# A change to a kernel

A Trainium2 kernel in raw Bass. Each change is traced through the code before it is run; then its result is given, and at the end why.

## The inputs

From the reference program:

~~~python
kernel_name = 'mk_seq_preln_d1_jaxref_r4_a7e169'
~~~

The reference program's inputs, by name, type and shape:

~~~text
L0_attn_x: float32 [4, 512, 512]
L0_attn_w_qkv: float32 [512, 1536]
L0_attn_w_out: float32 [512, 512]
L0_attn_ln_scale: float32 [32]
L0_attn_ln_bias: float32 [32]
L0_ffn_gate_weight: float32 [16, 512]
L0_ffn_expert_bias: float32 [16]
L0_ffn_gate_proj: float32 [16, 256, 512]
L0_ffn_up_proj: float32 [16, 256, 512]
L0_ffn_down_proj: float32 [16, 512, 256]
L0_ffn_shared_gate: float32 [256, 512]
L0_ffn_shared_up: float32 [256, 512]
L0_ffn_shared_down: float32 [512, 256]
~~~

## The kernel

This version passes the check below. Parts that the changes do not touch are left out, as marked.

~~~python
from contextlib import ExitStack
import numpy as np
import concourse.bass as bass
from concourse import mybir
F32 = mybir.dt.float32
F16 = mybir.dt.float16
I32 = mybir.dt.int32
ALU = mybir.AluOpType
ACT = mybir.ActivationFunctionType
AX_X = mybir.AxisListType.X
P = 128
B, N, E = 4, 512, 512
H, D = 16, 32
HG = P // D
NG = H // HG
T = B * N
MB = N // P
EC = E // P
NX, TOPK, NGR, GTOP = 16, 4, 4, 2
GSZ = NX // NGR
FF = 256
FC = FF // P
ROUTE_SCALE = 2.5
EPS = 1e-5
TB = T // P
RT = T * TOPK // P + NX
NT = TB + RT
WC = 32
XW = E + WC
XS, WS = 1024.0, 256.0
QS = 64.0
HMAX = 4096.0
NC6 = EC + FC
HC = NC6 // 2
PIECE = HC * E // 2
JB = T // P
NCOL = NX * JB
CH = NCOL // P
NEG = 1.0e30
class Tile:
    def __init__(self, r, lo):
        self.r, self.lo, self.par = r, lo, lo % 2
    def at(self, d=0):
        return self.lo + d if self.r is None else self.r * 2 + (self.lo + d)
    def plus(self, d):
        return Tile(self.r, self.lo + d)
    def uses(self, d=0):
        return self.lo // 2 + 1 + d if self.r is None else self.r + (self.lo // 2 + 1 + d)
    def is_(self, n):
        return self.r is None and self.lo == n
    def below(self, n):
        return self.r is None and self.lo < n
    def shared(self):
        return self.lo < TB
def tile_pairs(eng, lo, hi, step):
    with eng.Fori(0, (hi - lo) // 2) as r:
        step(Tile(r, lo))
        step(Tile(r, lo + 1))
def constants():
    c = {}
    inv = (1.0 / np.float32(10000.0) ** (np.arange(0, D, 2, dtype=np.float32) / np.float32(D))).astype(np.float32)
    t = np.arange(N, dtype=np.float32)[:, None] * inv[None, :]
    cos, sin = np.cos(t).astype(np.float32), np.sin(t).astype(np.float32)
    lay = lambda a: a.reshape(MB, P, D).transpose(1, 0, 2)
    c["rope_cos"] = lay(np.concatenate([cos, cos], 1))
    c["rope_sin"] = lay(np.concatenate([-sin, sin], 1))
    c["ident"] = np.eye(P)
    c["ident16"] = np.eye(P)
    i = np.arange(P)
    c["causal"] = i[:, None] <= i[None, :]
    c["before"] = i[:, None] < i[None, :]
    e = np.arange(NX)
    c["tie16"] = np.tile((e[None, :] < e[:, None]).reshape(1, NX * NX), (P, 1))
    g = np.arange(NGR)
    c["tie4"] = np.tile((g[None, :] < g[:, None]).reshape(1, NGR * NGR), (P, 1))
    c["iota"] = np.tile(np.arange(NCOL)[None, :], (P, 1))
    col = np.arange(NCOL).reshape(CH, P).T
    c["col_piece"] = col % JB
    c["col_onehot"] = (col // JB)[:, :, None] == e[None, None, :]
    c["col_id"] = np.repeat((col // JB + 1)[:, :, None], P, 2)
    c["token"] = np.arange(1, T + 1).reshape(TB, P).T
    c["free_row"] = (T + 1 + np.arange(P))[:, None]
    return {k: np.ascontiguousarray(v.reshape(P, -1).astype(np.float32)) for k, v in c.items()}
def build(nc, x, w_qkv, w_out, ln_scale, ln_bias, gate_w, expert_bias, w_experts, cst, out):
    ctx = ExitStack()
    with ctx:
        sb = lambda n, s, d=F32: ctx.enter_context(nc.sbuf_tensor(n, s, d))
        sem = lambda n: ctx.enter_context(nc.semaphore(n))
        x1_dram = nc.dram_tensor("x1_scratch", [TB, P, E], F32, kind="Internal").ap()
        xn_dram = nc.dram_tensor("xn_scratch", [T + P, XW], I32, kind="Internal").ap()
        w16_dram = nc.dram_tensor("w16_scratch", [(NX + 1) * P, 2, NC6, E], F16, kind="Internal").ap()
        EW = EC * 2 * FF
        arena = sb("arena", [P, (NX + 1) * EW])
        EARLY = 5
        SPLIT = 3
        stage = arena[:, EARLY * EW:EARLY * EW + 2 * HC * E].rearrange("p (j n) -> p j n", j=2)
        halves = arena[:, EARLY * EW + 2 * HC * E:EARLY * EW + 4 * HC * E].bitcast(F16).rearrange(
            "p (j h n) -> p j h n", j=2, h=2)
        top = [(EARLY + SPLIT) * EW]
        def over(shape):
            n = int(np.prod(shape))
            a = arena[:, top[0]:top[0] + n]
            top[0] += n
            assert top[0] <= (NX + 1) * EW
            return a.rearrange("p (a b) -> p a b", a=shape[0]) if len(shape) == 2 else a
        gu = arena[:].bitcast(F16).rearrange("p (e h c n) -> p e h c n", e=NX + 1, h=2, c=EC)
        wqkv = over([EC, 3 * E])
        wout = over([EC, E])
        xnT = over([EC, N])
        q16, k16 = (over([NG, N]).bitcast(F16).rearrange("p g (h n) -> p h g n", h=2) for _ in range(2))
        s_sq = over([HG, N])
        xres = over([MB, E])
        C = {k: sb("c_" + k, [P, v.shape[1]]) for k, v in cst.items()}
        ident = C["ident"][:]
        ident16 = sb("ident16", [P, P], F16)
        ln_s, ln_b = sb("ln_s", [P, 1]), sb("ln_b", [P, 1])
        eps = sb("eps", [P, 1])
        ones = sb("ones", [P, P])
        gwT = sb("gwT", [P, EC, NX])
        ebias = sb("ebias", [P, NX])
        wrow = sb("wrow", [P, MB, WC])
        slot_tab = sb("slot_tab", [P, CH, P])
        seen = sb("seen", [P, MB + 1, NX])
        row_id = sb("row_id", [P, RT], I32)
        expert_id = sb("expert_id", [P, RT], I32)
        oh4 = sb("oh4", [P, MB * TOPK * NX])
        tmp4 = sb("tmp4", [P, MB])
        tile_hot = sb("tile_hot", [P, CH, RT])
        d16, d16i, d2 = sb("d16", [P, 2, NX]), sb("d16i", [P, 2, NX], I32), sb("d2", [P, 3, CH])
        free = sb("free", [P, RT])
        att = ExitStack()
        sa = lambda n, s, d=F32: att.enter_context(nc.sbuf_tensor(n, s, d))
        xin = sa("xin", [P, MB, E])
        vtok = sa("vtok", [P, MB, E])
        qkn = sa("qkn", [P, 2 * E])
        s_p4 = sa("s_p4", [P, 2, HG, N])
        t1, t2 = s_sq[:, 0:2, :].rearrange("p j n -> p (j n)"), s_sq[:, 2:4, :].rearrange("p j n -> p (j n)")
        xn2 = s_p4[:, 0]
        qk32 = s_p4[:, 1, 2:4, :]
        x2T = s_p4[:, 1, 0:2, :].rearrange("p j (c n) -> p j c n", c=EC)
        ra = sa("ra", [P, MB * TOPK, P], F16)
        rb = sa("rb", [P, MB * TOPK, NCOL], F16)
        cmp = rb[:].rearrange("p i n -> p (i n)").bitcast(F32)
        cmp1, cmp2 = cmp[:, 0:MB * NX * NX], cmp[:, MB * NX * NX:2 * MB * NX * NX]
        st = sa("st", [P, MB, 6])
        mv = sa("mv", [P, MB, 2])
        sd = sa("sd", [P, MB])
        logit = sa("logit", [P, MB * NX])
        first = sa("first", [P, 3, MB])
        hs = sa("hs", [P, 3, 2 * H])
        rec = qkn[:, 0:N]
        xn16 = vtok[:].rearrange("p m e -> p (m e)").bitcast(F16).rearrange("p (m h e) -> p m h e", m=MB, h=2)
        attT = xnT
        sc, bi, mb, rank, ws = (sa(n, [P, MB, NX]) for n in ("sc", "bi", "mb", "rank", "ws"))
        sel = sa("sel", [P, MB, NX])
        gp = sa("gp", [P, 8, MB * NGR * 2])
        ek = sa("ek", [P, MB, TOPK])
        ki = sa("ki", [P, 3, MB * TOPK], I32)
        kf = sa("kf", [P, 2, MB * TOPK])
        tok4 = sa("tok4", [P, MB])
        att.close()
        moe = ExitStack()
        sm = lambda n, s, d=F32: moe.enter_context(nc.sbuf_tensor(n, s, d))
        xg = sm("xg", [P, 2, XW], I32)
        x1r = sm("x1r", [P, 2, E])
        wd = sm("wd", [P, 2, 2, FC, E], F16)
        xgT = sm("xgT", [P, 2, 2 * EC, P], F16)
        sg = sm("sg", [P, 2, FF])
        hh = sm("hh", [P, 2, FF])
        h16 = sm("h16", [P, 2, 2, FF], F16)
        hsc = sm("hsc", [P, 2, 4])
        hT = sm("hT", [P, 2, 2 * FC, P], F16)
        yy = sm("yy", [P, 2, E])
        gidx = sm("gidx", [P, 2], I32)
        sidx = sm("sidx", [P, 2], I32)
        wr = sm("wr", [P, 2])
        moe.close()
        bank = [ctx.enter_context(nc.psum_tensor(f"bank{i}", [P, 512], F32)) for i in range(8)]
        quad = lambda bk: bk[:].rearrange("p (c n) -> p c n", c=4)
        oct16 = lambda bk: bk[:].bitcast(F16).rearrange("p (c n) -> p c n", c=8)
        consts_in, wqkv_in, wout_in, experts_in = map(sem, ("consts_in", "wqkv_in", "wout_in", "experts_in"))
        stage_in = [sem("stage_in0"), sem("stage_in1")]
        halves_out = [sem("halves_out0"), sem("halves_out1")]
        hi_done, lo_done, xhi_done, xn16_ready, up_used = map(sem, (
            "hi_done", "lo_done", "xhi_done", "xn16_ready", "up_used"))
        xin_in, xres_in, x1_out, xn2_out = map(sem, ("xin_in", "xres_in", "x1_out", "xn2_out"))
        memset_done = sem("memset_done")
        var1, std1, xn_ready = sem("var1"), sem("std1"), sem("xn_ready")
        xT_ps, xT_sb, qkv_ps = sem("xT_ps"), sem("xT_sb"), sem("qkv_ps")
        rope_parts, centred, squares, hvar, hstd, qkn_ready = map(sem, (
            "rope_parts", "centred", "squares", "hvar", "hstd", "qkn_ready"))
        v_sb, qkT_ps, qkT_sb = sem("v_sb"), sem("qkT_ps"), sem("qkT_sb")
        qk_lo, high_written, norm_known, logits_sb = map(sem, ("qk_lo", "high_written", "norm_known", "logits_sb"))
        p4_done = [sem("p4_done_even"), sem("p4_done_odd")]
        scores_ps, sq_done, p4_masked, pv_done, att_done = map(sem, (
            "scores_ps", "sq_done", "p4_masked", "pv_done", "att_done"))
        proj_ps, x1_ready, var2, std2, xn2_ready = map(sem, ("proj_ps", "x1_ready", "var2", "std2", "xn2_ready"))
        x2T_ps, x2T_sb, logits_ps, scores_sig, sel_ready, pos_ps, ab_ready, tab_ps = map(sem, (
            "x2T_ps", "x2T_sb", "logits_ps", "scores_sig", "sel_ready", "pos_ps", "ab_ready", "tab_ps"))
        count_ps, tiles_known, ids_ps, ids_ready = map(sem, (
            "count_ps", "tiles_known", "ids_ps", "ids_ready"))
        weights_ready, weights_out, zeros_out, weights_here = map(sem, (
            "weights_ready", "weights_out", "zeros_out", "weights_here"))
        numbers = sem("numbers")
        xg_in = [sem("xg_in0"), sem("xg_in1")]
        rows_in = [sem("rows_in0"), sem("rows_in1")]
        wd_in = [sem("wd_in0"), sem("wd_in1")]
        added = sem("added")
        gT_ps, gT_sb, gu_ps, silu_done, h_ready, hT_ps, hT_sb, y_ps, y_sb = map(sem, (
            "gT_ps", "gT_sb", "gu_ps", "silu_done", "h_ready", "hT_ps", "hT_sb", "y_ps", "y_sb"))
        x1r_in = [sem("x1r_in0"), sem("x1r_in1")]
        fin_out = [sem("fin_out0"), sem("fin_out1")]
        ident_in = sem("ident_in")
        NCST = len(cst) - 1 + 6
        block = ctx.enter_context(nc.Block())
        FIRST = 9
        def all_tiles(eng, step, routing):
            for t in range(FIRST):
                step(Tile(None, t))
                routing(t)
            tile_pairs(eng, FIRST, TB - 1, step)
            for t in range(TB - 1, TB + 3):
                step(Tile(None, t))
            tile_pairs(eng, TB + 3, NT - 1, step)
            step(Tile(None, NT - 1))
        @block.sync
        def _(sp):
            sp.dma_start(xin[:], x[0]).then_inc(xin_in, 16)
            sp.dma_start(C["ident"][:], cst["ident"]).then_inc(ident_in, 16)
            sp.dma_start(wqkv, w_qkv).then_inc(wqkv_in, 16)
            for k, v in cst.items():
                if k != "ident":
                    sp.dma_start(C[k][:], v).then_inc(consts_in, 16)
            for j in range(HG):
                if j < 2:
                    sp.dma_start(ln_s[64 * j:64 * j + 64, :], ln_scale[64 * j:64 * j + 64, :]).then_inc(consts_in, 16)
                else:
                    sp.dma_start(ln_b[64 * j - 128:64 * j - 64, :], ln_bias[64 * j - 128:64 * j - 64, :]).then_inc(consts_in, 16)
            sp.dma_start(gwT[:], gate_w).then_inc(consts_in, 16)
            sp.dma_start(ebias[:], expert_bias).then_inc(consts_in, 16)
            sp.dma_start(xres[:], x[0]).then_inc(xres_in, 16)
            sp.dma_start(wout, w_out).then_inc(wout_in, 16)
            sp.wait_ge(memset_done, 1)
            zeros = s_p4[:, 0, 0:2, :].rearrange("p j n -> p (j n)")
            sp.dma_start(xn_dram[T:T + P, :], zeros[:, 0:XW].bitcast(I32)).then_inc(weights_out, 16)
            sp.dma_start(out[T:T + P, :], zeros[:, 0:E]).then_inc(zeros_out, 16)
            def load_half(n):
                if n >= 2:
                    sp.wait_ge(lo_done, 2 * (n - 1))
                e, j = divmod(n, 2)
                sp.dma_start(stage[:, j], w_experts[e][:, j]).then_inc(stage_in[j], 16)
            def store_half(n):
                sp.wait_ge(lo_done, 2 * (n + 1))
                e, j = divmod(n, 2)
                sp.dma_start(w16_dram[e * P:e * P + P, :, HC * j:HC * j + HC, :].rearrange("p h c n -> p h (c n)"),
                             halves[:, j]).then_inc(halves_out[j], 16)
            def load_expert(e):
                sp.dma_start(gu[:, bass.ds(e, 1)].rearrange("p a h c n -> p (a h) (c n)"),
                             w16_dram[bass.ds(e * P, P), :, 0:EC, :].rearrange("p h c n -> p h (c n)")
                             ).then_inc(experts_in, 16)
            def store_weights(b):
                sp.wait_ge(weights_ready, b + 1)
                sp.dma_start(xn_dram[N * b:N * b + N, E:XW].rearrange("(m p) e -> p m e", p=P),
                             wrow[:].bitcast(I32)).then_inc(weights_out, 16)
            NH = 2 * (NX + 1)
            load_half(0)
            load_half(1)
            for b in range(B):
                sp.wait_ge(xT_ps, MB * (b + 1))
                sp.dma_start(xin[:], x[min(b + 1, B - 1)]).then_inc(xin_in, 16)
                for n in range(8 * b, 8 * b + 8):
                    store_half(n)
                    load_half(n + 2)
                if b == 2:
                    for j in range(2):
                        sp.wait_ge(halves_out[j], 16 * EARLY)
                    for e in range(EARLY):
                        load_expert(e)
                if b:
                    store_weights(b - 1)
                sp.wait_ge(x1_ready, MB * (b + 1))
                sp.dma_start(x1_dram[MB * b:MB * b + MB].rearrange("m p e -> p m e"), xres[:]).then_inc(x1_out, 16)
                sp.wait_ge(xn16_ready, b + 1)
                sp.dma_start(xn_dram[N * b:N * b + N, 0:E].rearrange("(m p) e -> p m e", p=P),
                             xn16.rearrange("p m h e -> p m (h e)").bitcast(I32)).then_inc(xn2_out, 16)
                if b + 1 < B:
                    sp.wait_ge(x1_out, 16 * (b + 1))
                    sp.dma_start(xres[:], x[b + 1]).then_inc(xres_in, 16)
            def load_rows(t):
                k = t.par
                if not t.below(2):
                    sp.wait_ge(gT_ps, t.at(-1))
                sp.dma_start(xg[:, k, 0:E], xn_dram[bass.ds(t.at() * P, P), 0:E]).then_inc(rows_in[k], 16)
            def load_residual(t):
                sp.dma_start(x1r[:, t.par], x1_dram[bass.ds(t.at(), 1)].rearrange("m p e -> p (m e)")
                             ).then_inc(x1r_in[t.par], 16)
            def store_result(t):
                sp.wait_ge(y_sb, t.at(1))
                sp.dma_start(out[bass.ds(t.at() * P, P), :], yy[:, t.par]).then_inc(fin_out[t.par], 16)
            def load_down(t):
                k = t.par
                if not t.below(2):
                    sp.wait_ge(y_ps, t.at(-1))
                e = 0 if t.shared() else sp.value_load(expert_id[0:1, bass.ds(t.at(-TB), 1)], min_val=0, max_val=NX)
                sp.dma_start(wd[:, k].rearrange("p h c n -> p h (c n)"),
                             w16_dram[bass.ds(e * P, P), :, EC:NC6, :].rearrange("p h c n -> p h (c n)")
                             ).then_inc(wd_in[k], 16)
            def shared_step(t):
                if t.r is not None or t.lo < TB - 2:
                    load_rows(t.plus(2))
                if not t.below(3):
                    store_result(t.plus(-3))
                    load_residual(t.plus(-1))
            def shared_and_expert(t):
                shared_step(t)
                load_expert(t.at(EARLY - 1))
            sp.wait_ge(proj_ps, MB * B)
            sp.wait_ge(xT_sb, MB * (B + 1))
            sp.wait_ge(x1_out, 16 * B)
            sp.wait_ge(xn2_out, 16 * B)
            for t in range(2):
                load_rows(Tile(None, t))
                load_down(Tile(None, t))
                load_residual(Tile(None, t))
            for n in range(NH - 2, NH):
                store_half(n)
            shared_step(Tile(None, 0))
            for j in range(2):
                sp.wait_ge(halves_out[j], 16 * (NX + 1))
            LATE = NX + 1 - EARLY
            for t in (1, 2):
                shared_and_expert(Tile(None, t))
            tile_pairs(sp, 3, 1 + LATE, shared_and_expert)
            store_weights(B - 1)
            for t in range(1 + LATE, TB + 1):
                shared_step(Tile(None, t))
            sp.wait_ge(ids_ready, 1)
            load_down(Tile(None, TB))
            store_result(Tile(None, TB - 2))
            load_down(Tile(None, TB + 1))
            store_result(Tile(None, TB - 1))
            tile_pairs(sp, TB + 2, NT, load_down)
        @block.tensor
        def _(pe):
            pe.wait_ge(ident_in, 16)
            def transposed_rows(b, src, ready, m, done, copied):
                pe.wait_ge(ready, b * MB + (m + 1))
                if m >= 2:
                    pe.wait_ge(copied, b * MB + (m - 1))
                for c in range(EC):
                    mm = pe.transpose(quad(bank[4 + m % 2])[:, c], src[:, m, c * P:c * P + P], ident)
                mm.then_inc(done, 1)
            def qkv(b, m):
                pe.wait_ge(xT_sb, b * MB + (m + 1))
                for w in range(3):
                    if m:
                        pe.wait_ge(*((rope_parts, b * MB + m) if w < 2 else (v_sb, b * MB + m)))
                    for c in range(EC):
                        mm = pe.matmul(bank[w][:], xnT[:, c, m * P:m * P + P], wqkv[:, c, w * E:w * E + E],
                                       start=(c == 0), stop=(c == EC - 1))
                    mm.then_inc(qkv_ps, 1)
            def qk_transposes(b, m):
                pe.wait_ge(qkn_ready, b * MB + (m + 1))
                if m:
                    pe.wait_ge(qkT_sb, b * (2 * MB) + 2 * m)
                for w in range(2):
                    for g in range(NG):
                        mm = pe.transpose(quad(bank[6 + w])[:, g], qkn[:, w * E + g * P:w * E + g * P + P], ident)
                    mm.then_inc(qkT_ps, 1)
            def logits(b, m):
                pe.wait_ge(x2T_sb, b * MB + (m + 1))
                for c in range(EC):
                    mm = pe.matmul(bank[3][:, m * NX:m * NX + NX], x2T[:, m % 2, c, :], gwT[:, c, :],
                                   start=(c == 0), stop=(c == EC - 1))
                if m == MB - 1:
                    mm.then_inc(logits_ps, 1)
            def places(b, bk=bank[4]):
                pe.wait_ge(sel_ready, b + 1)
                for m in range(MB):
                    o = bk[:, m * NX:m * NX + NX]
                    pe.matmul(o, C["before"][:], sel[:, m, :], start=True, stop=False)
                    mm = pe.matmul(o, ones[:], seen[:, m, :], start=False, stop=True)
                mm.then_inc(pos_ps, 1)
            def table(b, bk=bank[5]):
                pe.wait_ge(ab_ready, b + 1)
                for h in range(CH):
                    for i in range(MB * TOPK):
                        mm = pe.matmul(bk[:, h * P:h * P + P], rb[:, i, h * P:h * P + P], ra[:, i, :],
                                       start=(i == 0), stop=(i == MB * TOPK - 1))
                mm.then_inc(tab_ps, 1)
            def sequence(b, before):
                if before is not None:
                    pe.wait_ge(x1_ready, b * MB)
                pe.wait_ge(wqkv_in, 16)
                pe.wait_ge(consts_in, 16 * NCST)
                pe.wait_ge(memset_done, 1)
                for m in range(MB):
                    qkv(b, m)
                    if m:
                        qk_transposes(b, m - 1)
                    if before is not None and m == 2:
                        pe.wait_ge(xT_sb, b * MB + MB)
                        for k in range(2):
                            transposed_rows(before, xn2, xn2_ready, k, x2T_ps, x2T_sb)
                if before is not None:
                    logits(before, 0)
                    for m in range(2, MB):
                        transposed_rows(before, xn2, xn2_ready, m, x2T_ps, x2T_sb)
                        logits(before, m - 1)
                    logits(before, MB - 1)
                qk_transposes(b, MB - 1)
                pe.wait_ge(qk_lo, b * (2 * MB) + 2 * MB)
                pe.wait_ge(v_sb, b * MB + MB)
                for i in range(NG * MB + 1):
                    if i < NG * MB:
                        g, kb = divmod(i, MB)
                        order = [(n, j) for n in range(3) for j in range(HG)]
                        for n, j in order:
                            if i and n == 0:
                                pe.wait_ge(sq_done, b * (NG * MB * HG) + (HG * (i - 1) + j + 1))
                            if i == 0 and n == 0 and j == 3 and before is not None:
                                pe.wait_ge(logits_sb, b)
                            r, kh, qh = slice(D * j, D * j + D), n // 2, n % 2
                            mm = pe.matmul(bank[j][:, 0:N - P * kb], k16[r, kh, g, P * kb:P * kb + P],
                                           q16[r, qh, g, P * kb:N], start=(n == 0), stop=(n == 2))
                            if n == 2:
                                mm.then_inc(scores_ps, 1)
# ... lines 428 to 454 left out
                for m in range(MB):
                    if m == 1 and before is not None:
                        pe.wait_ge(x1_ready, b * MB + 1)
                    transposed_rows(b + 1, xin, xn_ready, m, xT_ps, xT_sb)
            for m in range(MB):
                transposed_rows(0, xin, xn_ready, m, xT_ps, xT_sb)
            sequence(0, None)
            with pe.Fori(0, B - 1) as r:
# ... lines 463 to 469 left out
            def gather_T(t):
                k = t.par
                if t.shared():
                    pe.wait_ge(rows_in[k], t.uses() * 16)
                else:
                    pe.wait_ge(xg_in[k], t.plus(-TB).uses() * 16)
                if not t.below(2):
                    pe.wait_ge(gT_sb, t.at(-1))
                for c in range(2 * EC):
                    mm = pe.transpose(oct16(bank[k])[:, c], xg[:, k, 0:E].bitcast(F16)[:, c * P:c * P + P], ident16[:])
                mm.then_inc(gT_ps, 1)
            def gate_up(t, e, chunks):
                k = t.par
                for c in chunks:
                    for xh, wh in ((0, 0), (0, 1), (1, 0)):
                        w = gu[:, 0, wh, c, :] if e is None else gu[:, bass.ds(e, 1), wh, c, :]
                        mm = pe.matmul(bank[2 + k][:], xgT[:, k, xh * EC + c, :], w,
                                       start=(c == 0 and xh + wh == 0), stop=(c == EC - 1 and xh == 1))
                return mm
            def hidden_T(t):
                k = t.par
                pe.wait_ge(h_ready, t.at(1))
                if not t.below(1):
                    pe.wait_ge(hT_sb, t.at())
                for c in range(2 * FC):
                    mm = pe.transpose(oct16(bank[4])[:, c], h16[:, k, c // FC, (c % FC) * P:(c % FC) * P + P], ident16[:])
                mm.then_inc(hT_ps, 1)
            def down(t):
                k = t.par
                pe.wait_ge(hT_sb, t.at(1))
                pe.wait_ge(wd_in[k], 16 if t.shared() else t.plus(-TB).uses(1) * 16)
                if not t.below(2):
                    pe.wait_ge(y_sb, t.at(-1))
                for c in range(FC):
                    for hh_, wh in ((0, 0), (0, 1), (1, 0)):
                        mm = pe.matmul(bank[5 + k][:], hT[:, k, hh_ * FC + c, :], wd[:, k, wh, c, :],
                                       start=(c == 0 and hh_ + wh == 0), stop=(c == FC - 1 and hh_ == 1))
                mm.then_inc(y_ps, 1)
            def step(t):
                e = None if t.shared() else pe.value_load(expert_id[0:1, bass.ds(t.at(-TB), 1)], min_val=0, max_val=NX)
                if t.is_(TB):
                    pe.wait_ge(experts_in, 16 * (NX + 1))
                pe.wait_ge(gT_sb, t.at(1))
                if not t.below(2):
                    pe.wait_ge(h_ready, t.at(-1))
                gate_up(t, e, range(EC - 1))
# ... lines 516 to 545 left out
        def _(act):
            act.wait_ge(memset_done, 1)
            def split_hi(j, q, n):
                a = slice(q * PIECE, q * PIECE + PIECE)
                act.activation(halves[:, j, 0, a], stage[:, j, a], ACT.Copy, scale=WS).then_inc(high_written, 1)
                act.wait_ge(high_written, n)
                act.activation(stage[:, j, a], stage[:, j, a], ACT.Copy, scale=WS).then_inc(hi_done, 1)
            def split_next(b, i):
                j, q = i // 2 % 2, i % 2
                if q == 0:
                    act.wait_ge(stage_in[j], b * (16 * MB) + 16 * (i // 4 + 1))
                    if i >= 4 or not isinstance(b, int):
                        act.wait_ge(halves_out[j], b * (16 * MB) + 16 * (i // 4))
                split_hi(j, q, b * (NG * MB) + (i + 1))
            def copy_rows(b, m):
                act.wait_ge(x2T_ps, b * MB + (m + 1))
                act.activation(x2T[:, m % 2], quad(bank[4 + m % 2]), ACT.Copy).then_inc(x2T_sb, 1)
            def copy_logits(b):
                act.wait_ge(logits_ps, b + 1)
                act.activation(logit[:], bank[3][:, 0:MB * NX], ACT.Copy).then_inc(logits_sb, 1)
            def gate_scores(b):
                act.wait_ge(logits_sb, b + 1)
                act.activation(sc[:].rearrange("p m e -> p (m e)"), logit[:], ACT.Sigmoid).then_inc(scores_sig, 1)
            def qkT(b, m):
                for w, dst in enumerate((q16, k16)):
                    act.wait_ge(qkT_ps, b * (2 * MB) + (2 * m + w + 1))
                    act.activation(dst[:, 0, :, m * P:m * P + P], quad(bank[6 + w]), ACT.Identity,
                                   bias=ln_b[:, 0:1], scale=ln_s[:, 0:1])
                    if m or not isinstance(b, int):
                        act.wait_ge(qk_lo, b * (2 * MB) + (2 * m + w - 1))
                    act.activation(qk32[:, w, :].rearrange("p (c n) -> p c n", c=4), quad(bank[6 + w]), ACT.Identity,
                                   bias=ln_b[:, 0:1], scale=ln_s[:, 0:1]).then_inc(qkT_sb, 1)
            def deviation(n):
                act.wait_ge(var1, n)
                act.activation(first[:, 0, :], mv[:, :, 1], ACT.Sqrt, bias=eps[:, 0:1]).then_inc(std1, 1)
            def first_norm(n):
                act.wait_ge(norm_known, n)
                for m in range(MB):
                    act.activation(xin[:, m, :], xin[:, m, :], ACT.Identity, bias=first[:, 2, m:m + 1],
                                   scale=first[:, 1, m:m + 1]).then_inc(xn_ready, 1)
            def copy_first(b, m):
                act.wait_ge(xT_ps, b * MB + (m + 1))
                act.activation(xnT[:, :, m * P:m * P + P], quad(bank[4 + m % 2]), ACT.Copy).then_inc(xT_sb, 1)
            def sequence(b, before):
                for m in range(MB):
                    act.wait_ge(qkv_ps, b * (3 * MB) + (3 * m + 3))
                    if m == 0 and before is not None:
                        act.wait_ge(xn2_out, b * 16)
                    act.activation(vtok[:, m, :], bank[2][:], ACT.Copy).then_inc(v_sb, 1)
                    if m:
                        qkT(b, m - 1)
                    if before is not None and m == MB - 1:
                        copy_rows(before, 0)
                        copy_rows(before, 1)
                    act.wait_ge(centred, b * MB + (m + 1))
                    act.activation(t2, t1, ACT.Square).then_inc(squares, 1)
                    act.wait_ge(hvar, b * MB + (m + 1))
                    act.activation(hs[:, 1, :], hs[:, 0, :], ACT.Sqrt, bias=eps[:, 0:1], scale=1.0 / D).then_inc(hstd, 1)
                if before is not None:
                    copy_rows(before, 2)
                    copy_rows(before, 3)
                qkT(b, MB - 1)
                if before is not None:
                    copy_logits(before)
                def fourth(i, j):
                    act.wait_ge(sq_done, b * (NG * MB * HG) + (HG * i + j + 1))
                    if i >= 2:
                        act.wait_ge(pv_done, b * (NG * MB) + (i - 1))
                    w = N - P * (i % MB)
                    act.activation(s_p4[:, i % 2, j, 0:w], s_sq[:, j, 0:w], ACT.Square).then_inc(p4_done[1], 1)
                for i in range(NG * MB):
                    kb = i % MB
                    for j in range(HG):
                        act.wait_ge(scores_ps, b * (NG * MB * HG) + (HG * i + j + 1))
                        if i:
                            act.wait_ge(p4_done[j % 2], b * (NG * MB * 2) + (2 * i - 1 + j // 2))
                        act.activation(s_sq[:, j, 0:N - P * kb], bank[j][:, 0:N - P * kb], ACT.Square,
                                       scale=1.0 / (QS * QS)).then_inc(sq_done, 1)
                        if j == 2:
                            fourth(i, 1)
                    fourth(i, 3)
                    if i == 0 and before is not None:
                        gate_scores(before)
                    split_next(b, i)
                    if i == 13:
                        deviation(b + 2)
                    if i == 14:
                        first_norm(b + 2)
                copy_first(b + 1, 0)
                copy_first(b + 1, 1)
                act.wait_ge(var2, b + 1)
                act.activation(sd[:], mv[:, :, 1], ACT.Sqrt, bias=eps[:, 0:1]).then_inc(std2, 1)
                copy_first(b + 1, 2)
                copy_first(b + 1, 3)
                for m in range(MB):
                    act.wait_ge(xn2_ready, b * MB + (m + 1))
                    act.activation(xn16[:, m, 0, :], xn2[:, m, :], ACT.Copy, scale=XS).then_inc(xhi_done, 1)
            deviation(1)
            first_norm(1)
            for m in range(MB):
                copy_first(0, m)
            act.wait_ge(consts_in, 16 * NCST)
            sequence(0, None)
            with act.Fori(0, B - 1) as r:
                sequence(r + 1, r)
            for m in range(MB):
                copy_rows(B - 1, m)
            copy_logits(B - 1)
            gate_scores(B - 1)
            for i in range(4):
                split_next(B, i)
            def copy_hidden(t):
                k = t.par
                act.wait_ge(hT_ps, t.at(1))
                if not t.below(2):
                    act.wait_ge(y_ps, t.at(-1))
                act.activation(hT[:, k], oct16(bank[4])[:, 0:2 * FC], ACT.Copy).then_inc(hT_sb, 1)
            def copy_T(t):
                k = t.par
                act.wait_ge(gT_ps, t.at(1))
                if not t.below(2):
                    act.wait_ge(gu_ps, t.at(-1))
                act.activation(xgT[:, k], oct16(bank[k]), ACT.Copy).then_inc(gT_sb, 1)
            def step(t):
                k = t.par
                if not t.is_(0):
                    copy_hidden(t.plus(-1))
                act.wait_ge(gu_ps, t.at(1))
                if not t.below(2):
                    act.wait_ge(up_used, t.at(-1))
                act.activation(sg[:, k], bank[2 + k][:, 0:FF], ACT.Silu, scale=1.0 / (XS * WS)).then_inc(silu_done, 1)
                if not t.is_(NT - 1):
                    copy_T(t.plus(1))
            copy_T(Tile(None, 0))
            all_tiles(act, step, lambda t: None)
            copy_hidden(Tile(None, NT - 1))
        @block.gpsimd
        def _(pool):
            pool.memset(eps[:], EPS)
            pool.memset(ones[:], 1.0)
            pool.memset(seen[:, 0, :], 0.0)
            pool.memset(slot_tab[:], 0.0)
            pool.memset(wrow[:], 0.0)
            pool.memset(s_p4[:, 0, 0:2, :], 0.0)
            pool.drain()
            pool.memset(tile_hot[:], 0.0).then_inc(memset_done, 1)
            pool.wait_ge(consts_in, 16 * NCST)
            def sequence(b):
                for i in range(NG * MB):
                    for j in range(HG):
                        pool.wait_ge(p4_done[j % 2], b * (NG * MB * 2) + (2 * i + j // 2 + 1))
                        d = s_p4[:, i % 2, j, 0:P]
                        pool.tensor_tensor(d, d, C["causal"][:], ALU.mult).then_inc(p4_masked, 1)
                    split_lo(b, i)
            def split_lo(b, i):
                j, q = i // 2 % 2, i % 2
                a = slice(q * PIECE, q * PIECE + PIECE)
                pool.wait_ge(hi_done, b * (NG * MB) + (i + 1))
                pool.tensor_tensor(halves[:, j, 1, a], stage[:, j, a], halves[:, j, 0, a], ALU.subtract
                                   ).then_inc(lo_done, 1)
            sequence(0)
            with pool.Fori(0, B - 1) as r:
                sequence(r + 1)
            for i in range(4):
                split_lo(B, i)
            def weight(t):
                k = t.par
                pool.wait_ge(gT_ps, t.at(1))
                pool.wait_ge(h_ready, t.at(-1))
                e = pool.value_load(expert_id[0:1, bass.ds(t.at(-TB), 1)], min_val=0, max_val=NX)
                pool.tensor_copy(wr[:, k:k + 1], xg[:, k, E:XW].bitcast(F32)[:, bass.ds(e, 1)]
                                 ).then_inc(weights_here, 1)
            def gather_numbers(t, again=False):
                if not t.below(TB + 2):
                    pool.wait_ge(xg_in[t.par], t.plus(-TB).uses(0 if again else -1) * 16)
                pool.tensor_copy(gidx[:, t.par:t.par + 1], row_id[:, bass.ds(t.at(-TB), 1)]).then_inc(numbers, 1)
            def scatter_numbers(t):
                pool.tensor_copy(sidx[:, t.par:t.par + 1], row_id[:, bass.ds(t.at(-TB), 1)]).then_inc(numbers, 1)
            def gather(t):
                k = t.par
                pool.indirect_dma_start(out=xg[:, k], out_offset=None, in_=xn_dram,
                                        in_offset=bass.IndirectOffsetOnAxis(ap=gidx[:, k:k + 1], axis=0)
                                        ).then_inc(xg_in[k], 16)
            def scatter(t):
                k = t.par
                pool.indirect_dma_start(out=out, out_offset=bass.IndirectOffsetOnAxis(ap=sidx[:, k:k + 1], axis=0),
                                        in_=yy[:, k], in_offset=None, compute_op=ALU.add).then_inc(added, 16)
            def weight_and_rows(t):
                weight(t.plus(-2))
                pool.wait_ge(weights_here, t.at(-1 - TB))
                pool.wait_ge(numbers, t.at(-1 - TB) * 2 if not t.below(TB + 4) else t.at(2 - TB))
                if t.is_(NT - 1):
                    gather_numbers(t.plus(-1), again=True)
                else:
                    gather_numbers(t.plus(1))
                gather(t)
            def step(t):
                weight_and_rows(t)
                pool.wait_ge(y_sb, t.at(-3))
                pool.wait_ge(added, t.at(-4 - TB) * 16)
                scatter_numbers(t.plus(-3))
                scatter(t.plus(-4))
            pool.wait_ge(ids_ready, 1)
            gather_numbers(Tile(None, TB))
            pool.wait_ge(xn2_out, 16 * B)
            pool.wait_ge(weights_out, 16 * (B + 1))
            pool.wait_ge(gT_ps, TB - 1)
            pool.wait_ge(numbers, 1)
            gather_numbers(Tile(None, TB + 1))
            gather(Tile(None, TB))
            pool.wait_ge(gT_ps, TB)
            pool.wait_ge(numbers, 2)
            scatter_numbers(Tile(None, TB))
            gather(Tile(None, TB + 1))
            gather_numbers(Tile(None, TB + 2))
            for t in range(TB + 2, TB + 4):
                weight_and_rows(Tile(None, t))
            for k in range(2):
                pool.wait_ge(fin_out[k], 16 * TB // 2)
            pool.wait_ge(zeros_out, 16)
            t = Tile(None, TB + 4)
            weight_and_rows(t)
            pool.wait_ge(y_sb, t.at(-3))
            scatter_numbers(t.plus(-3))
            scatter(t.plus(-4))
            step(Tile(None, TB + 5))
            tile_pairs(pool, TB + 6, NT - 2, step)
            step(Tile(None, NT - 2))
            step(Tile(None, NT - 1))
            for t in range(NT, NT + 4):
                t = Tile(None, t)
                if t.below(NT + 2):
                    weight(t.plus(-2))
                pool.wait_ge(y_sb, t.at(-3))
                pool.wait_ge(added, t.at(-4 - TB) * 16)
                pool.wait_ge(numbers, RT + t.at(-2 - TB))
                if t.below(NT + 3):
                    scatter_numbers(t.plus(-3))
                else:
# ... lines 785 to 788 left out
        def _(dve):
            heads = lambda a: a.rearrange("p (h d) -> p h d", d=D)
            per_head = lambda a: a.unsqueeze(2).to_broadcast([P, 2 * H, D])
            def norm_stats(m, src, last):
                dve.bn_stats(st[:, m, :], src[:, m, :])
                if last is not None:
                    dve.drain()
                    for k in range(MB):
                        i = dve.bn_aggr(mv[:, k, :], st[:, k, :])
                    i.then_inc(last, 1)
            def normed(dst, src, ready):
                dve.reciprocal(sd[:], sd[:])
                dve.drain()
                for m in range(MB):
                    dve.tensor_scalar(dst[:, m, :], src[:, m, :], mv[:, m, 0:1], sd[:, m:m + 1],
                                      ALU.subtract, ALU.mult).then_inc(ready, 1)
# ... lines 805 to 810 left out
            def compare(val, n):
                q = "p (m e f) -> p m e f"
                c1 = cmp1[:, 0:MB * n * n].rearrange(q, m=MB, e=n)
                c2 = cmp2[:, 0:MB * n * n].rearrange(q, m=MB, e=n)
                f = val.unsqueeze(2).to_broadcast([P, MB, n, n])
                e = val.unsqueeze(3).to_broadcast([P, MB, n, n])
                dve.tensor_tensor(c1, f, e, ALU.is_gt)
                dve.tensor_tensor(c2, f, e, ALU.is_equal)
                dve.drain()
            def ranks(dst, n, tie):
                q = "p (m e f) -> p m e f"
                c1 = cmp1[:, 0:MB * n * n].rearrange(q, m=MB, e=n)
                c2 = cmp2[:, 0:MB * n * n].rearrange(q, m=MB, e=n)
                dve.tensor_tensor(c2, c2, tie.rearrange("p (e f) -> p e f", e=n).unsqueeze(1).to_broadcast(
                    [P, MB, n, n]), ALU.mult)
                dve.drain()
                dve.tensor_tensor(c1, c1, c2, ALU.add)
                dve.drain()
                dve.tensor_reduce(dst, c1, AX_X, ALU.add)
                dve.drain()
            def group_sums(b):
                dve.tensor_copy(tok4[:], C["token"][:, bass.ds(b * MB, MB)])
                dve.wait_ge(scores_sig, b + 1)
                dve.tensor_tensor(bi[:], sc[:], ebias[:].unsqueeze(1).to_broadcast([P, MB, NX]), ALU.add)
# ... lines 835 to 849 left out
            def group_choice():
                gs = gp[:, 6, 0:n1].rearrange("p (m g) -> p m g", m=MB)
                compare(gs, NGR)
                ranks(gp[:, 7, 0:n1].rearrange("p (m g) -> p m g", m=MB), NGR, C["tie4"][:])
                dve.tensor_scalar(gp[:, 5, 0:n1], gp[:, 7, 0:n1], float(GTOP), None, ALU.is_lt)
                dve.drain()
                dve.tensor_scalar(gp[:, 4, 0:n1], gp[:, 5, 0:n1], NEG, -NEG, ALU.mult, ALU.add)
                dve.tensor_tensor(groups(mb[:]), groups(bi[:]), member(gp[:, 5, 0:n1]), ALU.mult)
                dve.drain()
                dve.tensor_tensor(groups(mb[:]), groups(mb[:]), member(gp[:, 4, 0:n1]), ALU.add)
                dve.drain()
            def expert_choice():
                ranks(rank[:], NX, C["tie16"][:])
                dve.tensor_scalar(sel[:], rank[:], float(TOPK), None, ALU.is_lt)
                dve.drain()
                for m in range(MB):
                    i = dve.tensor_tensor(seen[:, m + 1, :], seen[:, m, :], sel[:, m, :], ALU.add)
                    if m == MB - 1:
                        i.then_inc(sel_ready, 1)
                    dve.drain()
# ... lines 870 to 886 left out
            def chosen(dst, val):
                c1 = cmp1[:, 0:MB * TOPK * NX].rearrange("p (m k e) -> p m k e", m=MB, k=TOPK)
                dve.tensor_tensor(c1, oh, val, ALU.mult)
                dve.drain()
                dve.tensor_reduce(dst, c1, AX_X, ALU.add)
                dve.drain()
            def choice_values():
                chosen(ek[:], C["iota"][:, 0:NX].unsqueeze(1).unsqueeze(1).to_broadcast([P, MB, TOPK, NX]))
# ... lines 895 to 910 left out
            def place_rows(m):
                for i in range(m * TOPK, m * TOPK + TOPK):
                    dve.tensor_scalar(ra[:, i, :], C["iota"][:, 0:P], kf[:, 0, i:i + 1], None, ALU.is_equal)
                    k = dve.tensor_scalar(rb[:, i, :], C["iota"][:], kf[:, 1, i:i + 1], tok4[:, i // TOPK:i // TOPK + 1],
                                          ALU.is_equal, ALU.mult)
                if m == MB - 1:
                    k.then_inc(ab_ready, 1)
            def add_table(b, bk=bank[5]):
                dve.wait_ge(tab_ps, b + 1)
                dve.tensor_tensor(slot_tab[:].rearrange("p h r -> p (h r)"), slot_tab[:].rearrange("p h r -> p (h r)"),
                                  bk[:, 0:NCOL], ALU.add)
            def first_norm_stats(n):
                dve.wait_ge(xin_in, n * 16)
                for m in range(MB):
                    norm_stats(m, xin, var1 if m == MB - 1 else None)
            def first_norm(n):
                dve.wait_ge(std1, n)
                dve.reciprocal(first[:, 1, :], first[:, 0, :])
                dve.drain()
                dve.scalar_tensor_tensor(out=first[:, 2, :], in0=mv[:, :, 0], scalar=-1.0, in1=first[:, 1, :],
                                         op0=ALU.mult, op1=ALU.mult).then_inc(norm_known, 1)
            def finish(b, g):
                dve.wait_ge(pv_done, b * (NG * MB) + (g * MB + MB))
                dve.reciprocal(rec, bank[7][:])
                dve.drain()
                dve.tensor_tensor(attT[:, g, :], bank[6][:], rec, ALU.mult).then_inc(att_done, 1)
            def split_qk(b, m):
                for w, dst in enumerate((q16, k16)):
                    dve.wait_ge(qkT_sb, b * (2 * MB) + (2 * m + w + 1))
                    dve.tensor_tensor(dst[:, 1, :, m * P:m * P + P], qk32[:, w, :].rearrange("p (c n) -> p c n", c=4),
                                      dst[:, 0, :, m * P:m * P + P], ALU.subtract).then_inc(qk_lo, 1)
            def sequence(b, before):
# ... lines 943 to 1016 left out
                for m in range(MB):
                    dve.wait_ge(xhi_done, b * MB + (m + 1))
                    i = dve.scalar_tensor_tensor(out=xn16[:, m, 1, :], in0=xn2[:, m, :], scalar=XS, in1=xn16[:, m, 0, :],
                                                 op0=ALU.mult, op1=ALU.subtract)
                i.then_inc(xn16_ready, 1)
            first_norm_stats(1)
            first_norm(1)
# ... lines 1024 to 1069 left out
            def find_rows():
                dve.wait_ge(ids_ps, 1)
                dve.tensor_scalar(free[:], bank[7][:, 0:RT], 0.0, C["free_row"][:, 0:1], ALU.is_equal, ALU.mult)
                dve.drain()
                dve.scalar_tensor_tensor(out=free[:], in0=bank[7][:, 0:RT], scalar=-1.0, in1=free[:],
                                         op0=ALU.add, op1=ALU.add)
                dve.tensor_copy(expert_id[:], bank[7][:, RT:2 * RT])
                dve.drain()
                dve.tensor_copy(row_id[:], free[:]).then_inc(ids_ready, 1)
# ... lines 1079 to 1099 left out
            def hidden(t):
                k = t.par
                h, mx = hh[:, k], hsc[:, k, 0:1]
                dve.wait_ge(silu_done, t.at(1))
# ... lines 1104 to 1116 left out
                dve.drain()
                if not t.below(2):
                    dve.wait_ge(hT_ps, t.at(-1))
                dve.tensor_scalar(h16[:, k, 0], h, hsc[:, k, 2:3], None, ALU.mult)
# ... lines 1121 to 1123 left out
            def output(t):
                k = t.par
                if t.shared():
                    dve.wait_ge(x1r_in[k], t.uses() * 16)
                    if not t.below(2):
                        dve.wait_ge(fin_out[k], t.uses(-1) * 16)
                    dve.wait_ge(y_ps, t.at(1))
                    dve.scalar_tensor_tensor(out=yy[:, k], in0=bank[5 + k][:], scalar=hsc[:, k, 3:4], in1=x1r[:, k],
                                             op0=ALU.mult, op1=ALU.add).then_inc(y_sb, 1)
                    return
                if t.below(TB + 2):
                    dve.wait_ge(fin_out[k], 16 * TB // 2)
                else:
# ... lines 1137 to 1139 left out
            def step(t):
                hidden(t)
                if not t.is_(0):
                    output(t.plus(-1))
            all_tiles(dve, step, routing)
            output(Tile(None, NT - 1))
def kernel(**inputs):
# ... lines 1147 to 1153 left out
    gu = np.concatenate([gate, up], 1).transpose(0, 2, 1).reshape(NX + 1, EC, P, 2 * FF)
    dn = down.transpose(0, 2, 1).reshape(NX + 1, FC, P, E)
    chunks = np.concatenate([gu, dn], 1).transpose(0, 2, 1, 3)
    arrays = {
# ... lines 1158 to 1160 left out
        "ln_scale": put(np.tile(a["attn_ln_scale"], HG)[:, None]),
        "ln_bias": put(np.tile(a["attn_ln_bias"], HG)[:, None]),
        "gate_w": put(a["ffn_gate_weight"].T.reshape(EC, P, NX).transpose(1, 0, 2)),
        "expert_bias": put(np.tile(a["ffn_expert_bias"][None, :], (P, 1))),
# ... lines 1165 to 1168 left out
    dram = lambda n, v: nc.dram_tensor(n, v.shape, F32, kind="ExternalInput").ap()
    aps = {k: dram(k, v) for k, v in arrays.items()}
    cst = {k: dram("const_" + k, v) for k, v in consts.items()}
    out = nc.dram_tensor("out", (T + P, E), F32, kind="ExternalOutput").ap()
# ... lines 1173 to 1177 left out
~~~

## The check

Each version is built for the chip and then run in the instruction-level simulator with its race detector on. The run must end, and the outputs must be finite and agree with the reference within bounds. A version can fail by a data race, a semaphore race, a deadlock, NaN or inf, wrong values, a read of memory that it has not written, or a refusal by the build. The simulator fills memory that was never written with NaN and refuses most reads of bytes that still belong to an earlier tile.

## Change 1, to the kernel above

~~~diff
--- before.py
+++ after.py
@@ -162,6 +162,7 @@
         moe = ExitStack()
         sm = lambda n, s, d=F32: moe.enter_context(nc.sbuf_tensor(n, s, d))
         xg = sm("xg", [P, 2, XW], I32)
+        hT = sm("hT", [P, 2, 2 * FC, P], F16)
         x1r = sm("x1r", [P, 2, E])
         wd = sm("wd", [P, 2, 2, FC, E], F16)
         xgT = sm("xgT", [P, 2, 2 * EC, P], F16)
@@ -169,7 +170,6 @@
         hh = sm("hh", [P, 2, FF])
         h16 = sm("h16", [P, 2, 2, FF], F16)
         hsc = sm("hsc", [P, 2, 4])
-        hT = sm("hT", [P, 2, 2 * FC, P], F16)
         yy = sm("yy", [P, 2, E])
         gidx = sm("gidx", [P, 2], I32)
         sidx = sm("sidx", [P, 2], I32)
@@ -262,6 +262,11 @@
                 sp.wait_ge(weights_ready, b + 1)
                 sp.dma_start(xn_dram[N * b:N * b + N, E:XW].rearrange("(m p) e -> p m e", p=P),
                              wrow[:].bitcast(I32)).then_inc(weights_out, 16)
+            def load_rows(t):
+                k = t.par
+                if not t.below(2):
+                    sp.wait_ge(gT_ps, t.at(-1))
+                sp.dma_start(xg[:, k, 0:E], xn_dram[bass.ds(t.at() * P, P), 0:E]).then_inc(rows_in[k], 16)
             NH = 2 * (NX + 1)
             load_half(0)
             load_half(1)
@@ -280,17 +285,17 @@
                     store_weights(b - 1)
                 sp.wait_ge(x1_ready, MB * (b + 1))
                 sp.dma_start(x1_dram[MB * b:MB * b + MB].rearrange("m p e -> p m e"), xres[:]).then_inc(x1_out, 16)
+                if b == B - 1:
+                    sp.wait_ge(xT_ps, MB * (B + 1))
+                    sp.wait_ge(xn2_out, 16)
+                    for t in range(2):
+                        load_rows(Tile(None, t))
                 sp.wait_ge(xn16_ready, b + 1)
                 sp.dma_start(xn_dram[N * b:N * b + N, 0:E].rearrange("(m p) e -> p m e", p=P),
                              xn16.rearrange("p m h e -> p m (h e)").bitcast(I32)).then_inc(xn2_out, 16)
                 if b + 1 < B:
                     sp.wait_ge(x1_out, 16 * (b + 1))
                     sp.dma_start(xres[:], x[b + 1]).then_inc(xres_in, 16)
-            def load_rows(t):
-                k = t.par
-                if not t.below(2):
-                    sp.wait_ge(gT_ps, t.at(-1))
-                sp.dma_start(xg[:, k, 0:E], xn_dram[bass.ds(t.at() * P, P), 0:E]).then_inc(rows_in[k], 16)
             def load_residual(t):
                 sp.dma_start(x1r[:, t.par], x1_dram[bass.ds(t.at(), 1)].rearrange("m p e -> p (m e)")
                              ).then_inc(x1r_in[t.par], 16)
@@ -319,7 +324,6 @@
             sp.wait_ge(x1_out, 16 * B)
             sp.wait_ge(xn2_out, 16 * B)
             for t in range(2):
-                load_rows(Tile(None, t))
                 load_down(Tile(None, t))
                 load_residual(Tile(None, t))
             for n in range(NH - 2, NH):
~~~

### Trace

1. Hunks in order.
   - Hunks 1 and 2 move `hT` from behind `hsc` to directly behind `xg`. `x1r`, `wd`, `xgT`, `sg`, `hh`, `h16` and `hsc` shift; `yy` and later do not.
   - Hunks 3 and 5 move the definition of `load_rows` up in the sync program, with its body unchanged.
   - Hunk 4 adds, at `b == B - 1`, waits on `xT_ps` 20 and `xn2_out` 16, then `load_rows` of tiles 0 and 1. These touch `xg`, `xn_dram` and `rows_in`.
   - Hunk 6 removes those two loads from behind the four waits `proj_ps`, `xT_sb`, `x1_out` and `xn2_out` 64.

2. Bytes from the common base.
   - Attention side: `xin` 0–8192, `vtok` 8192–16384, `qkn` 16384–20480, `s_p4` 20480–36864. `xn2 = s_p4[:, 0]`, so its rows are m=0 at 20480–22528, m=1 to 24576, m=2 to 26624, m=3 to 28672.
   - Expert side, before: `xg` 0–4352, `x1r` to 8448, `wd` to 16640, `xgT` to 20736, `sg` to 22784.
   - After: `xg` to 4352, `hT` to 6400, `x1r` to 10496, `wd` to 18688, `xgT` to 22784, `sg` to 24832, `hh` to 26880, `h16` to 28928, `hsc` to 28960.
   - The total is unchanged, so space is no issue.

3. Do the early loads hit live `xin`? `xg` lies inside `xin`. `xT_ps` gets 4 increments before the sequences and 4 in each of four, so 20 is its last value. PE transposes `xin` for it after `xn_ready` 20, which follows ACT's normalisation and DVE's statistics. The last `xin` load was needed for those statistics. Closed by `sp.wait_ge(xT_ps, MB * (B + 1))`.

4. Can `xn2_out` 16 be met by a mixture of DMA increments? ACT does `act.wait_ge(xn2_out, b * 16)` before its first `vtok` write of each sequence after the first. Batch 1's store needs `xn16_ready` 2, which needs ACT's later `xhi_done`. Batch 0's 16 is therefore complete before batch 1's store is issued. At b=3, ACT has already seen 48 before `x1_ready` 16 can arrive. Rows 0–255 belong to batch 0 and columns 0:E are disjoint from the weight stores at E:XW. The wait is sound.

5. Can the `xT_ps` 20 wait deadlock? PE's last transposes need `xn_ready` 20, `xT_sb` 17 and 18 from `copy_first(4, 0)` and `copy_first(4, 1)`, and `x1_ready` 13. None of these needs the batch 3 store of `xn16`. Halves 24–31 are stored and 32–33 loaded earlier in this trip, so `split_next(B, i)` is fed. No cycle.

6. Shifted `x1r` and `wd`: they now cover more of `vtok` and 2304 bytes of `qkn`. Their first loads remain behind `proj_ps` 16 and `xn2_out` 64. The projection follows the use of `rec`, and the store has read `xn16` by then. No printed line opens a hazard. `hT` lies in dead `xin`.

7. Who held `xgT` back before? `gather_T(0)` waits `rows_in[0]` 16. Formerly that load followed `xn2_out` 64, which followed `xn16_ready` 4. That is the increment on DVE's last
   `scalar_tensor_tensor(out=xn16[:, m, 1, :], in0=xn2[:, m, :], ...)`.
   So `copy_T(0)`, behind `gT_ps` 1, came after every DVE read of `xn2`. Now the load is issued before `sp.wait_ge(xn16_ready, b + 1)`, and the chain is gone.

8. Does another line order it? `copy_T(0)` writes `xgT` slot 0 at 18688–20736, which includes the first 64 floats of `xn2` m=0. ACT before it: `xhi_done` 13–16, `copy_rows(3, 0..3)`, `copy_logits`, `gate_scores`, four `split_next(4, i)`, then `gT_ps` 1. `copy_rows` covers PE's reads of `xn2` through `x2T_ps`, but of DVE's signals those transposes wait only for `xn2_ready`, raised before DVE's subtractions. The waits of these four `split_next` calls concern `stage_in` and `high_written`. None follows DVE's `xn16` loop. PE's gather waits only `rows_in`. Lines 463–469 and 516–545 of PE are left out and might hold a wait; none is assumed.

9. Next trip: `copy_T(1)` waits `gT_ps` 2 after `gu_ps` 1, and writes 20736–22784, nearly all of m=0 and 256 bytes of m=1. The Silu of tile 0 writes `sg` slot 0 at 22784–23808, inside m=1. `up_used` is skipped for tiles below 2, so no DVE wait appears there either. A middle tile such as t=4 waits on `h_ready` 3, after DVE has left the sequence. The exposure is the first tiles.

10. Weighing: residency, deadlock and semaphore counts close. What remains is DVE's last reads of `xn2` against ACT's writes of `xgT` and `sg` over the same bytes, with the ordering chain removed. The Trainium skill describes engines as parallel and synchronised only by semaphores. If timing lets DVE finish first the values survive, yet a race detector should report the unordered pair. The forecast is a data race, tempered by the unseen PE lines.

Verdict before the run: it fails with a data race (chance of passing: 30 in 100).

### Result

The version failed with a data race.

~~~text
RaceCondition: Single-core race (core 0)
WRITE(xgT) without proper synchronization with prior op READ(s_p4) which is DVE instruction #771, but this WRITE is only synchronized with DVE instructions through #770.
Prior Instruction I-6200 : DVE TensorScalarPtr wait:S[xhi_done]>=R[DVE_tmp_5710] out=[dt.float16@vtok_set+512:[[4096, 128], [1, 512]]] in=[dt.float32@s_p4_set:[[4096, 128], [1, 512]], 1024, dt.float16@vtok_set:[[4096, 128], [1, 512]]] op0=AluOpType.mult reverse0=False op1=AluOpType.subtract reverse1=False apply_transpose=False is_tensor_scalar_addr=False is_scalar_tensor_tensor=True is_tensor_tensor_scan=False negate_second_output=False 
Current Instruction I-4373 : ACT Activation wait:S[gT_ps]>=1 out=[dt.float16@xgT_set:[[2048, 128], [1, 1024]]] in=[dt.float16@bank0_set:[[1024, 128], [1, 1024]], 0, 1, 0] func=ActivationFunctionType.Copy  update:S[gT_sb]++1
~~~

## Trying a fix

Steps 7 and 8 found this. ACT's `xgT` write waits only on `gT_ps` 1, while DVE #771 is the m=0 read of `xn2` in the `xn16` loop. The repair must order ACT behind all four reads. `xn16_ready` B before `copy_T(0)` does, and covers `xgT` slot 1 and `sg` too.

~~~diff
--- before.py
+++ after.py
@@ -681,4 +681,5 @@
                 if not t.is_(NT - 1):
                     copy_T(t.plus(1))
+            act.wait_ge(xn16_ready, B)
             copy_T(Tile(None, 0))
             all_tiles(act, step, lambda t: None)
~~~

`xn16_ready` reaches 4 on the last DVE read of `xn2`, so every later ACT write there is ordered. DVE needs `xhi_done` 16 for it, which ACT raises earlier in its own program, so no cycle appears. The early loads stay, and `x1_ready` 16 ahead of them protects banks 0 and 1. `hsc` now overlaps `x2T`, but `silu_done` should order that. The left-out lines are the remaining risk. Chance of passing: 88 in 100.

The patched version passed the check.

The run confirms that the added wait ends the reported race, and no second fault shows; it was not run on a chip. The try says that ACT must follow all four reads, which is more than the bytes need: ACT's writes to `xgT` and `sg` end at 24832, so they meet rows m=0 to m=2 of `xn2` but not m=3. The wait covers m=3 only because `xn16_ready` is raised once, after the last row. The patch cures the fault and keeps both early loads and the `hT` move. It gives up ACT's first copy running beside DVE's last `xn16` work. The same wait in PE's program before its first `gather_T` should also serve, since `copy_T(0)` waits for `gT_ps`, but it would hold the transposes too; it was not run. That `x1_ready` 16 protects banks 0 and 1 rests on left-out lines.

## Why change 1 failed

The deciding rule, from the Trainium skill's architecture overview, is that engines run in parallel and only semaphores order them. In the passing kernel both loads stood behind `sp.wait_ge(xn2_out, 16 * B)`, and the batch 3 store that completes this count waits for `xn16_ready` 4.

A chip is exposed too: an early write would spoil inputs of the low half of `xn16`. ACT's earlier work may usually let DVE win; not run.

The trace in hindsight. The trace's forecast was right. Steps 7 and 8 decided it, including the overlap of 64 floats.

Step 1 is false in "Hunk 6 removes those two loads" and in "Hunks 3 and 5 move the definition": the diff prints five hunks. The third adds the definition, the fourth both adds the early loads and drops the old definition, and the fifth removes the loads.

Step 6 is false in "they now cover more of `vtok`": `x1r` and `wd` together covered all 8192 bytes before and after. Only the share in `qkn` grew, from 256 to 2304.

Step 8 left PE's unprinted lines open; the message shows that they hold no wait ordering this pair. Step 9's further pairs, `copy_T(1)` and the Silu, are not in the message and were likely exposed; in the patched version they follow the added wait.

To carry over. When a load is issued ahead of a wait, follow its semaphore to every consumer, those reached through further semaphores included, and check which buffers each one writes, especially if the same change shifts overlaid buffers: the old wait may have guarded another engine's accesses there.
